# A change to a kernel

A Trainium2 kernel in raw Bass. Each change is traced through the code before it is run; then its result is given, and at the end why.

## The inputs

The reference program's inputs, by name, type and shape:

~~~text
L0_attn_x: float32 [1, 2048, 512]
L0_attn_ln1_g: float32 [512]
L0_attn_ln1_b: float32 [512]
L0_attn_ln2_g: float32 [512]
L0_attn_ln2_b: float32 [512]
L0_attn_tm_g: float32 [512]
L0_attn_tm_b: float32 [512]
L0_attn_time_decay: float32 [512]
L0_attn_time_first: float32 [512]
L0_attn_Wk: float32 [512, 512]
L0_attn_Wv: float32 [512, 512]
L0_attn_Wr: float32 [512, 512]
L0_attn_Wo: float32 [512, 512]
L0_attn_bo: float32 [512]
L0_attn_cm_g: float32 [512]
L0_attn_cm_b: float32 [512]
L0_attn_Wck: float32 [512, 2048]
L0_attn_Wcv: float32 [2048, 512]
L0_attn_Wcr: float32 [512, 512]
L0_ffn_gate_w: float32 [512, 32]
L0_ffn_e_bias: float32 [32]
L0_ffn_Wu: float32 [32, 512, 256]
L0_ffn_Wd: float32 [32, 256, 512]
L0_ffn_Wsu: float32 [512, 1024]
L0_ffn_Wsd: float32 [1024, 512]
~~~

## The kernel

This version passes the check below. Parts that the changes do not touch are left out, as marked.

~~~python
import concourse.bass as bass
from concourse import mybir
from contextlib import ExitStack
F = mybir.dt.float32
R = mybir.dt.float32r
HALF = mybir.dt.float16
I32 = mybir.dt.int32
U32 = mybir.dt.uint32
ALU = mybir.AluOpType
ACT = mybir.ActivationFunctionType
AX = mybir.AxisListType.X
P = 128
T, H = 2048, 512
NT = T // P
BT = 4
NB = NT // BT
# ... lines 17 to 20 left out
SI = 1024
NSI = SI // P
E, EI, TOPK, GROUPS = 32, 256, 4, 4
# ... lines 24 to 26 left out
GROUP = 12
# ... lines 28 to 35 left out
    def __init__(self, engine, sem, base=0):
        self.engine, self.sem, self.base, self.k = engine, sem, base, 0
# ... lines 38 to 45 left out
    engine.nop(nofuse=True)
def program(nc, a, out, scratch):
    ctx = ExitStack()
    sem_names = {}
    def sem(name):
        if name not in sem_names:
            sem_names[name] = ctx.enter_context(nc.semaphore(name))
        return sem_names[name]
    def at(name, shape, dt, kb):
        return nc.alloc_sbuf_tensor_at(name, shape, dt, offset=SBUF0 + int(kb * KB))
    with ctx:
# ... lines 57 to 65 left out
        ident = at("ident", [P, P], F, 200.5)
# ... lines 67 to 78 left out
        wck = [[at(f"wck_{s}{q}", [P, C, BLK], R, 32 * n + 8 * q) for q in range(4)] for n, s in enumerate(("hi", "lo"))]
        wcr = [at(f"wcr_{s}", [P, C, H], R, 64 + 8 * n) for n, s in enumerate(("hi", "lo"))]
# ... lines 81 to 92 left out
        mix = [[at(f"mix_{s}{n}", [P, C, BLK], R, kb) for s, kb in zip(("hi", "lo"), kbs)]
               for n, kbs in enumerate(((136, 144), (128, 172.5)))]
        wr = [at(f"wr_{s}", [P, C, H], R, kb) for s, kb in (("hi", 152.5), ("lo", 164.5))]
        wcv = [[at(f"wcv_{s}{n}", [P, C, H], R, kb) for s, kb in zip(("hi", "lo"), kbs)]
# ... lines 97 to 103 left out
        chain_f = at("chain_f", [P, 3, 12], F, 184)
        chain_i = at("chain_i", [P, 2, 12], I32, 184.25)
        tm_g, tm_b, decay, tf_g, om_g, tf_b, dsum, dwb, vm = (at(name, [P, C], F, 184.5 + n / 32) for n, name in enumerate(
            ("tm_g", "tm_b", "decay", "tf_g", "om_g", "tf_b", "dsum", "dwb", "vm")))
        r2 = at("r2", [P, NT], F, 184.8125)
        nm2 = at("nm2", [P, NT], F, 184.875)
        bns0, bns1 = (at(name, [P, 4, 6], F, 185 + n / 4) for n, name in enumerate(("bns0", "bns1")))
        bna0, bna1 = (at(name, [P, 4, 2], F, 185.125 + n / 4) for n, name in enumerate(("bna0", "bna1")))
        vring = at("vring", [P, 4, 2 * H], R, 80)
        g2b = at("g2b", [P, 4, H], F, 96)
        f1 = at("f1", [P, 2, BT, H], F, 104)
        f2 = at("f2", [P, BT, H], F, 120)
        hb = at("hb", [P, BT, H], F, 128)
        xcT = [at(f"xcT_{s}", [P, C, BLK + 1], R, 136 + 8.0625 * n) for n, s in enumerate(("hi", "lo"))]
        rc = at("rc", [P, BT, H], F, 152.5)
        ra = at("ra", [P, 2, BLK], F, 160.5)
        ksp = [at(f"ksp_{s}", [P, 2, BLK], R, 164.5 + 4 * n) for n, s in enumerate(("hi", "lo"))]
        hT = [at(f"hT_{c}", [P, 2, BLK], R, kb) for c, kb in enumerate((172.5, 176.5, 196, 186))]
        gw = [at(f"gw_{s}", [P, C, E], R, 180.5 + 0.5 * n) for n, s in enumerate(("hi", "lo"))]
        gwf = at("gwf", [P, C, E], F, 181.5)
        sgT = at("sgT", [E, BLK], F, 182)
        tmp = at("tmp", [P, BT, H], F, 186)
        scores = at("scores", [P, NT, E], F, 194)
        wsu = [at(f"wsu_{s}", [P, C, SI], R, 16 * n) for n, s in enumerate(("hi", "lo"))]
        wsd = [at(f"wsd_{s}", [P, NSI, H], R, 32 + 16 * n) for n, s in enumerate(("hi", "lo"))]
        hTb = at("hTb", [P, 2, 2, C, BLK], R, 64)
        so = at("so", [P, BT, H], F, 112)
        raw3 = [at("raw3a", [P, 2, C * 2 * P], F, 120), at("raw3b", [P, 2, C * 2 * P], F, 96)]
        big = [at(f"big{n}", [P, NT, E], F, kb) for n, kb in enumerate((186, 188, 190, 192, 196, 198))]
        cmp4 = at("cmp4", [P, E, E], F, 186)
        hot_p = at("hot_p", [P, 2, NT, P], HALF, 172.5)
        hot_q = at("hot_q", [P, 2, NT, SLOT_TILES], HALF, 152.5)
        iota_p = at("iota_p", [P, P], F, 180.5)
        iota_q = at("iota_q", [P, SLOT_TILES], F, 181)
        token = at("token", [P, NT], F, 181.375)
        four = at("four", [P, NT], F, 181.4375)
        before = at("before", [P, GROUPS, GROUPS], F, 181.5)
        top8 = at("top8", [P, NT, 8], F, 181.5625)
        ebias = at("ebias", [P, E], F, 182.0625)
        small = at("small", [P, 8, NT * GROUPS], F, 182.1875)
        smi = at("smi", [P, 2, NT * GROUPS], I32, 184.1875)
        slot_i = at("slot_i", [P, TOPK, NT], I32, 184.6875)
        share = at("share", [P, NT, E], F, 158.5)
        ends_i = at("ends_i", [P, E], I32, 185.1875)
        owner_i = at("owner_i", [P, SLOT_TILES], I32, 185.3125)
        passes_i = at("passes_i", [P, 2], I32, 185.6875)
        ids = at("ids", [P, SLOT_TILES], I32, 206.0)
        rows_i = at("rows_i", [P, SLOT_TILES], I32, 206.5)
        spare = at("spare", [P, SLOT_TILES], F, 207)
        hot_f = at("hot_f", [P, NT, SLOT_TILES], HALF, 96)
        wu4 = at("wu4", [P, 4, C * EI], F, 120)
        wd4 = at("wd4", [P, 4, EI // P * H], F, 136)
        XRING, YRING = 6, 4
        xg = [at(f"xg{n}", [P, H + E], F, 2.125 * n + (96 if n < 3 else 64)) for n in range(XRING)]
# ... lines 158 to 165 stand in the diff
        bank = [ctx.enter_context(nc.psum_tensor(f"bank{i}", [P, 512], F)) for i in range(8)]
        block = ctx.enter_context(nc.Block())
        RSQRT_STEPS = 3 + 9
        def rsqrt_of(dve, st, v, y, half, magic, t):
            st.do(nc.vector.tensor_scalar(half, v.bitcast(I32), 1, None, ALU.logical_shift_right))
            st.sync()
            st.do(nc.vector.tensor_scalar(magic, half, -1.0, float(0x5F3759DF), ALU.mult, ALU.add))
            st.sync()
            st.do(nc.vector.tensor_copy(y, magic.bitcast(F)))
            for _ in range(3):
                st.sync()
                st.do(nc.vector.scalar_tensor_tensor(out=t, in0=y, scalar=-0.5, in1=y, op0=ALU.mult, op1=ALU.mult))
                st.sync()
                st.do(nc.vector.tensor_tensor(t, t, v, ALU.mult))
                st.sync()
                st.do(nc.vector.scalar_tensor_tensor(out=y, in0=t, scalar=1.5, in1=y, op0=ALU.add, op1=ALU.mult))
            st.sync()
        def rsqrt(dve, st, v, y):
            rsqrt_of(dve, st, v, y, nsci[:, 0], nsci[:, 1], nsc[:, 15])
        STATS_STEPS = 2 * BT + 1
        def stats(dve, st, src, eps):
            for j in range(BT):
                st.do(nc.vector.bn_stats(bns[:, j], src[:, j]))
            st.sync(apart=True)
            for j in range(BT):
                st.do(nc.vector.bn_aggr(bna[:, j], bns[:, j]))
            st.sync()
            st.do(nc.vector.tensor_scalar(nsc[:, 1], bna[:, :, 1], eps, None, ALU.add))
            st.sync()
        SETS = ((0, 1), (2, 3, 4, 5), (6, 7, 8, 9), (10, 11, 12, 13), (14, 15))
        f1_flat = f1[:].rearrange("p a j d -> p (a j) d")
        def xt(t):
            return f1_flat[:, t] if t < 8 else xq[:, t - 8]
        def flat(m):
            return m[:].rearrange("p c n -> p (c n)")
        SPLITS = {"wr": wr, "wcr": wcr, **{f"wck{q}": [wck[0][q], wck[1][q]] for q in range(4)},
                  **{f"wcv{q}": wcv[q // 2] for q in range(4)}}
        SPLIT_ORDER = ("wr", "wcv0", "wck0", "wcr", "wcv1", "wcv2", "wck1", "wck2", "wck3", "wcv3")
        def split_count(name):
            return SPLIT_ORDER.index(name) + 1
        def raw_loaded(name):
            return ("wcv_raw", 16 * int(name[3]) + 16) if name.startswith("wcv") else (f"{name}_raw", 16)
        def act_hi(act, name):
            hi, lo = SPLITS[name]
            loaded, count = raw_loaded(name)
            act.wait_ge(sem(loaded), count)
            nc.scalar.activation(flat(hi), flat(raws[name]), ACT.Copy).then_inc(sem("whi"), 1)
        def dve_lo(dve, name):
            hi, lo = SPLITS[name]
            dve.wait_ge(sem("whi"), split_count(name))
            nc.vector.tensor_tensor(flat(lo), flat(raws[name]), flat(hi), ALU.subtract).then_inc(sem("wlo"), 1)
        def dve_params(dve, st):
            dve.wait_ge(sem("pt_in"), 16 * 4)
            st.do(nc.vector.tensor_tensor(tf_g[:], tf[:], tm_g[:], ALU.mult))
# ... lines 220 to 333 left out
        def act_mix_hi(act, b, c):
            hi, lo = mix[b % 2]
            act.wait_ge(sem("mix_in"), b * C + c + 1)
            nc.scalar.activation(hi[:, c], mx[b % 2][:, c], ACT.Copy).then_inc(sem("mixhi_in"), 1)
# ... lines 338 to 406 left out
        def stage1_gpsimd(pool):
# ... lines 408 to 411 left out
            nc.gpsimd.memset(ident[:], 0.0).then_inc(sem("cst"), 1)
# ... lines 413 to 415 left out
            nc.gpsimd.affine_select(out=ident[:], in_=ident[:], compare_op=ALU.not_equal, fill=1.0, base=0,
# ... lines 417 to 429 left out
        def pe_turn(pe, b, *chunks):
            for c in chunks:
                if b * C + c >= 2:
                    pe.wait_ge(sem("mix_in"), b * C + c - 1)
                for j in range(BT):
                    i = nc.tensor.transpose(bank[4 + c % 2][:, j * P:(j + 1) * P],
                                            xt(b * BT + j)[:, c * P:(c + 1) * P], ident[:])
                i.then_inc(sem("tr_in"), 1)
        def pe_gate(pe, b, *tiles):
            hilo = mix[b % 2]
            for j in tiles:
# ... lines 441 to 444 left out
                split_product(bank[6 + t % 2][:], lambda s, c: hilo[s][:, c, j * P:(j + 1) * P],
# ... lines 446 to 492 left out
        def split_product(dst, lhs, rhs, n):
            parts = [(0, 0), (0, 1), (1, 0)]
            for c in range(n):
                for k, (l, r) in enumerate(parts):
                    i = nc.tensor.matmul(dst, lhs(l, c), rhs(r, c), start=c == 0 and k == 0,
                                         stop=c == n - 1 and k == 2)
            return i
# ... lines 500 to 524 left out
        def stage1_sync(sp):
            for name, credit in (("u_in", 4), ("h_st", 16), ("kc_free", 2), ("klo_in", 2), ("vc_done", 2),
                                 ("loTH_in", 8), ("ht_st", 16),
                                 ("bs_st", 16), ("xt4", 2), ("u4", 2), ("r4", 2), ("at4", 2), ("al4", 2),
# ... lines 529 to 626 left out
        def dve_tail_a(dve, b):
            dve.wait_ge(sem("vc_done"), 2 + NCI * (b + 1))
# ... lines 629 to 649 left out
        def stage2_vector(dve, front):
# ... lines 651 to 667 left out
            with dve.Fori(1, NB - 1) as b:
# ... lines 669 to 682 left out
        def act_hi_xc(act, b, first=False):
# ... lines 684 to 686 left out
            else:
                for s in range(2):
                    nc.scalar.activation(xcT[s][:, :, 0:1], xcT[s][:, :, BLK:BLK + 1], ACT.Copy).then_inc(sem("carry2"), 1)
                act.wait_ge(sem("carry2"), 2 + 2 * b)
            for c in range(C):
                act.wait_ge(sem("trT_in"), b * C + c + 1)
                nc.scalar.activation(xcT[0][:, c, 1:BLK + 1], bank[6 + c % 2][:], ACT.Copy).then_inc(sem("hiT_in"), 1)
# ... lines 694 to 698 left out
        def act_inner(act, n, i, router=None):
            act.wait_ge(sem("kc_in"), n + 1)
            act.wait_ge(sem("klo_in"), n + 1)
            nc.scalar.activation(ra[:, i % 2], bank[4 + i % 2][:], ACT.Relu).then_inc(sem("kc_free"), 1)
            act.wait_ge(sem("kc_free"), n + 3)
            nc.scalar.activation(ra[:, i % 2], ra[:, i % 2], ACT.Square).then_inc(sem("sq"), 1)
            if router is not None:
                act_router_before(act, router, i)
            act.wait_ge(sem("sq"), n + 1)
            act.wait_ge(sem("vc_done"), n + 1)
            nc.scalar.activation(ksp[0][:, i % 2], ra[:, i % 2], ACT.Copy).then_inc(sem("khi_in"), 1)
        def act_hi_h(act, b, c):
            act.wait_ge(sem("trH_in"), b * C + c + 1)
            act.wait_ge(sem("ht_st"), 16 * C * b + 16)
            nc.scalar.activation(hT[c][:, 0], bank[6 + c % 2][:], ACT.Copy).then_inc(sem("hiTH_in"), 1)
# ... lines 714 to 720 left out
        def act_router_behind(act, b, i):
# ... lines 722 to 724 left out
            if i == TH_AT + 2:
                wait_apart(act, sem("tsc_in"), b + 1)
                nc.scalar.activation(scores[:, bass.ds(b * BT, BT)].rearrange("p j e -> p (j e)"), bank[6][:, 0:BT * E],
                                     ACT.Copy).then_inc(sem("sc_in"), 1)
        EARLY = {0: "wcv2", 1: "wck1", 2: "wck2", 3: "wck3", 5: "wcv3"}
        def act_block2(act, b, first=False, last=False):
# ... lines 731 to 740 left out
        def stage2_scalar(act):
            act.wait_ge(sem("gwf_in"), 16)
            nc.scalar.activation(gw[0][:], gwf[:], ACT.Copy).then_inc(sem("gwhi"), 1)
            act_block2(act, 0, first=True)
            act.wait_ge(sem("wst"), 32 * 4)
            with act.Fori(1, NB - 1) as b:
                act_block2(act, b)
            act_block2(act, NB - 1, last=True)
# ... lines 749 to 752 left out
        def stage2_gpsimd(pool):
            with pool.Fori(0, NB) as b:
                for i in range(NCI):
                    pool_inner(pool, b * NCI + i, i)
        def pe_inner_up(pe, n, i, weights, rhs):
            pe.wait_ge(sem("kc_free"), n + 1)
            split_product(bank[4 + i % 2][:], lambda s, c: weights[s][:, c, i * P:(i + 1) * P],
                          rhs, C).then_inc(sem("kc_in"), 1)
        def pe_inner_down(pe, n, i, last, rhs):
            pe.wait_ge(sem("klo_in"), n + 3)
            for j in range(BT):
                for k, (l, r) in enumerate(((0, 0), (0, 1), (1, 0))):
                    m = nc.tensor.matmul(bank[j][:], ksp[l][:, i % 2, j * P:(j + 1) * P], rhs(r),
                                         start=i == 0 and k == 0, stop=i == last and k == 2)
            m.then_inc(sem("vc_done"), 1)
# ... lines 768 to 774 left out
        def pe_turn_norm(pe, b, c):
            if c >= 2:
                pe.wait_ge(sem("loTH_in"), 8 + b * C + c - 1)
            for j in range(BT):
                m = nc.tensor.transpose(bank[6 + c % 2][:, j * P:(j + 1) * P], hb[:, j, c * P:(c + 1) * P], ident[:])
            m.then_inc(sem("trH_in"), 1)
        def pe_inner(pe, b, i, n, up, down, router, rc_done=None):
            if router and i == TH_AT + 2:
                pe.wait_ge(sem("sg_in"), b + 1)
            up(i)
            if router and i == TH_AT:
# ... lines 786 to 789 left out
            if router and i == TH_AT + 1:
                pe_logits(pe, b, 2)
                pe_logits(pe, b, 3)
            if i >= 2:
                down(i - 2)
            if router and i == TH_AT:
                pe.wait_ge(sem("kc_free"), n + 3)
# ... lines 797 to 800 left out
            if router and i == TH_AT + 2:
                pe_scores(pe, b)
        def pe_scores(pe, b):
            wait_apart(pe, sem("sg_in"), b + 1)
            for j in range(BT):
                m = nc.tensor.transpose(bank[6][:, j * E:(j + 1) * E], sgT[:, j * P:(j + 1) * P], ident[0:E, 0:E])
            m.then_inc(sem("tsc_in"), 1)
        def pe_turn_xc(pe, b, c):
# ... lines 809 to 814 left out
            for j in range(BT):
                m = nc.tensor.transpose(bank[6 + c % 2][:, j * P:(j + 1) * P], rows[:, j, c * P:(c + 1) * P], ident[:])
            m.then_inc(sem("trT_in"), 1)
        def pe_block2(pe, b, first=False, last=False):
            pe.wait_ge(sem("loT_in"), b * C + C)
            for j in range(BT):
                if j >= 2:
                    pe.wait_ge(sem("rc_in"), b * BT + j - 1)
                split_product(bank[6 + j % 2][:], lambda s, c: xcT[s][:, c, 1 + j * P:1 + (j + 1) * P],
                              lambda s, c: wcr[s][:, c], C).then_inc(sem("rcp_in"), 1)
            def down(i):
# ... lines 826 to 833 left out
            for i in range(NCI):
                pe_inner(pe, b - 1, i, b * NCI + i, up, down, not first, b * BT + BT)
            for i in (NCI - 2, NCI - 1):
                if not last:
# ... lines 838 to 840 left out
                down(i)
        def stage2_tensor(pe):
# ... lines 843 to 848 left out
            with pe.Fori(1, NB - 1) as b:
                pe_block2(pe, b)
            pe_block2(pe, NB - 1, last=True)
# ... lines 852 to 863 left out
        def sp_block2(sp, b, first=False, last=False):
            def ring(i):
                n = b * NCI + i
                if not (first and i < 4):
                    wait_apart(sp, sem("vc_done"), n - 1)
                if first and i % 4 == 0:
                    sp.wait_ge(sem("wst"), 32 * max(2, i // 4 + 1))
                sp.dma_start(vring[:, i % 4].bitcast(F), wcv_d[i]).then_inc(sem(f"vr_in{i % 4}"), 16)
            if not last:
                wait_apart(sp, sem("trT_in"), b * C + C)
                if first:
                    sp.wait_ge(sem("sum0_in"), BT)
                sp.dma_start(f2[:], z_rows[bass.ds(b + 1, 1)].rearrange("a p j d -> p (a j) d")).then_inc(sem("zl_in"), 16)
            for i in range(4):
                ring(i)
            if not first:
                sp_tail2(sp, b - 1)
                if not last:
                    wait_apart(sp, sem("xp_st"), 16 * b)
                    sp.dma_start(f1[:, bass.ds((b + 1) & 1, 1)].rearrange("p a j d -> p (a j) d"),
                                 x_rows[bass.ds(b + 1, 1)].rearrange("a p j d -> p (a j) d")).then_inc(sem("x2_in"), 16)
            if first:
                store_wcv(sp, 2)
            ring(4)
            if first:
                sp.wait_ge(sem("wst"), 32 * 3)
                sp_raw(sp, "wcv3", wcv_rows[3])
            if not first:
                sp_hT(sp, b - 1)
            for i in range(5, NCI):
                if first and i == 9:
                    store_wcv(sp, 3)
                ring(i)
        def stage2_sync(sp):
            gates_stored(sp)
            sp_block2(sp, 0, first=True)
            with sp.Fori(1, NB - 1) as b:
                sp_block2(sp, b)
            sp_block2(sp, NB - 1, last=True)
        N3 = NB * NCI
        BETWEEN_AT = 2
        def pe_block3(pe, b, router=False, between=None):
            pe.wait_ge(sem("hb_in"), 16 * b + 16)
            def down(i):
                if i == 0:
                    if b == 0:
                        pe.wait_ge(sem("u_in"), NB * BT + 4)
                    else:
                        pe.wait_ge(sem("sh_in"), b * BT)
                pe.wait_ge(sem(f"wsd_lo{i // 4}"), i % 4 // 2 + 1)
                pe_inner_down(pe, N3 + b * NSI + i, i, NSI - 1, lambda s: wsd[s][:, i])
            rhs = lambda s, c: hTb[:, bass.ds(b & 1, 1), s, c].rearrange("p a t -> p (a t)")
            def up(i):
                pe.wait_ge(sem(f"wsu_lo{i // 4}"), i % 4 // 2 + 1)
                pe_inner_up(pe, N3 + b * NSI + i, i, wsu, rhs)
            for i in range(NSI):
# ... lines 920 to 925 stand in the diff
            pe.wait_ge(sem("sel_in"), 1)
            sel = big[3][:].rearrange("p n e -> p (n e)")
            nc.tensor.matmul(bank[6][:], tri[:], sel, start=True, stop=True)
            nc.tensor.matmul(bank[7][:], onesq[:], sel, start=True, stop=True).then_inc(sem("cnt_in"), 1)
        def pe_ids(pe, choices):
            for k in choices:
                pe.wait_ge(sem("hot_in"), k + 1)
                for n in range(NT):
                    m = nc.tensor.matmul(bank[6][:, 0:SLOT_TILES], hot_p[:, k % 2, n], hot_q[:, k % 2, n],
                                         start=k == 0 and n == 0, stop=k == TOPK - 1 and n == NT - 1)
                m.then_inc(sem("ids_mm"), 1)
        def stage3_tensor(pe):
# ... lines 938 to 944 stand in the diff
                return wsu[m][:, :, 2 * k * P:2 * (k + 1) * P], raw3[k % 2][:, 0].rearrange("p (c n) -> p c n", c=C)
            return wsd[m][:, 2 * k:2 * k + 2], raw3[k % 2][:, 1].rearrange("p (c n) -> p c n", c=2)
        def act_hi3(act, *parts):
            for which, k in parts:
                act.wait_ge(sem(f"raw3_in{k % 2}"), 32 * (k // 2) + 32)
                act.wait_ge(sem("kc_in"), N3)
                dst, src = part3(0, which, k)
                nc.scalar.activation(dst, src, ACT.Copy).then_inc(sem("w3hi"), 1)
        def lo3(engine, ops, *parts):
            for which, k in parts:
# ... lines 955 to 961 stand in the diff
                    act_hi3(act, *((("u", 2),), (("d", 2), ("u", 3)), (("d", 3),))[i])
                if i == 3 and router:
# ... lines 964 to 969 stand in the diff
                nc.scalar.activation(so[:, j], bank[j][:], ACT.Copy).then_inc(sem("sh_in"), 1)
# ... lines 971 to 978 stand in the diff
            nc.gpsimd.iota(iota_q[:], [[1, SLOT_TILES]], base=0, channel_multiplier=0, allow_small_or_imprecise_dtypes=True)
            nc.gpsimd.iota(token[:], [[P, NT]], base=1, channel_multiplier=1, allow_small_or_imprecise_dtypes=True)
            nc.gpsimd.iota(four[:], [[TOPK, NT]], base=0, channel_multiplier=0, allow_small_or_imprecise_dtypes=True)
            nc.gpsimd.iota(spare[:], [[0, SLOT_TILES // 2], [P, 2]], base=T + 1, channel_multiplier=1,
                           allow_small_or_imprecise_dtypes=True)
            nc.gpsimd.memset(before[:], 1.0).then_inc(sem("num_in"), 1)
            pool.wait_ge(sem("num_in"), 1)
            nc.gpsimd.affine_select(out=before[:], in_=before[:], compare_op=ALU.is_gt, fill=0.0, base=0,
                                    pattern=[[1, GROUPS], [-1, GROUPS]], channel_multiplier=0).then_inc(sem("num_in"), 1)
        def pool_block3(pool, b, first=False, last=False):
            for i in range(NSI):
                pool_inner(pool, N3 + b * NSI + i, i)
                if first and i < 4:
                    lo3(pool, nc.gpsimd, ORDER3[4 + i])
                if first and i == TH_AT + 2:
                    pool_numbers(pool)
            if last:
                first_gathers(pool)
        def stage3_gpsimd(pool):
            pool_block3(pool, 0, first=True)
            with pool.Fori(1, NB - 1) as b:
                pool_block3(pool, b)
            pool_block3(pool, NB - 1, last=True)
        def sp_raw3(sp, k):
            if k >= 2:
                sp.wait_ge(sem("wsu_lo0"), k - 1)
                sp.wait_ge(sem("wsd_lo0"), k - 1)
            sp.dma_start(raw3[k % 2][:, 0].rearrange("p (c n) -> p c n", c=C),
                         square("L0_ffn_Wsu")[:, :, 2 * k * P:2 * (k + 1) * P]).then_inc(sem(f"raw3_in{k % 2}"), 16)
            sp.dma_start(raw3[k % 2][:, 1].rearrange("p (c n) -> p c n", c=2),
                         square("L0_ffn_Wsd")[:, 2 * k:2 * k + 2]).then_inc(sem(f"raw3_in{k % 2}"), 16)
        def sp_hTb(sp, b):
            sp.dma_start(hTb[:, b % 2].bitcast(F), hT_d[b]).then_inc(sem("hb_in"), 16)
        wu_rows = a["L0_ffn_Wu"].rearrange("e (c p) i -> e p c i", p=P)
        wd_rows = a["L0_ffn_Wd"].rearrange("e (c p) i -> e p c i", p=P)
        def load(sp, e, s):
            sp.dma_start(wu4[:, s].rearrange("p (c n) -> p c n", c=C),
                         wu_rows[bass.ds(e, 1)].rearrange("a p c i -> p (a c) i")).then_inc(sem(f"w4_in{s}"), 16)
            sp.dma_start(wd4[:, s].rearrange("p (c n) -> p c n", n=H),
                         wd_rows[bass.ds(e, 1)].rearrange("a p c i -> p (a c) i")).then_inc(sem(f"w4_in{s}"), 16)
        def landed(sp, r, s):
            wait_apart(sp, sem(f"w4_in{s}"), 32 * r + 32)
            sp.sem_inc(sem("win"), 1)
        def first_experts(sp):
            sp.wait_ge(sem("wsu_lo1"), 2)
            sp.wait_ge(sem("wsd_lo1"), 2)
            sp.wait_ge(sem("lg_in"), NB)
            for s in range(4):
                load(sp, s, s)
        def stage3_sync(sp):
            sp.wait_ge(sem("trT_in"), NB * C)
            sp_raw3(sp, 0)
            sp_raw3(sp, 1)
# ... lines 1032 to 1037 left out
            sp.wait_ge(sem("vc_done"), 2 + N3)
# ... lines 1039 to 1043 left out
            for b in range(NB):
                if b + 2 < NB:
                    sp.wait_ge(sem("kc_in"), N3 + (b + 1) * NSI)
# ... lines 1047 to 1059 left out
                sp.wait_ge(sem("sh_in"), (b + 1) * BT)
                sp.dma_start(shx_rows[b], so[:]).then_inc(sem("bs_st"), 16)
        def routing_vector(dve):
# ... lines 1063 to 1167 left out
                shape_q = [P, NT, SLOT_TILES]
                run(v.tensor_tensor(hot_f[:], iota_q[:].unsqueeze(1).to_broadcast(shape_q),
                                    col(q).unsqueeze(2).to_broadcast(shape_q), ALU.is_equal))
                v.tensor_tensor(hot_q[:, k % 2], hot_f[:], token[:].unsqueeze(2).to_broadcast(shape_q),
                                ALU.mult).then_inc(sem("hot_in"), 1)
                dve.wait_ge(sem("hot_in"), k + 1)
            for m in range(SLOT_TILES // E):
                sh = [P, E, E]
                run(v.tensor_tensor(cmp4[:], ends.unsqueeze(1).to_broadcast(sh),
                                    iota_q[:, m * E:(m + 1) * E].unsqueeze(2).to_broadcast(sh), ALU.is_le))
                run(v.tensor_reduce(small[:, 3 + m // 2, (m % 2) * E:(m % 2) * E + E], cmp4[:], AX, ALU.add))
            owner = small[:, 3:5].rearrange("p a b -> p (a b)")[:, 0:SLOT_TILES]
            run(v.tensor_scalar(owner, owner, float(E - 1), None, ALU.min))
            single = small[:, 6:8].rearrange("p a b -> p (a b)")[:, 0:SLOT_TILES].bitcast(I32)
            shifted = smi[:].rearrange("p a b -> p (a b)")[:, 0:SLOT_TILES]
            run(v.tensor_copy(single, owner))
            run(v.tensor_copy(owner_i[:], owner))
            for k in range(1, PACK):
                n = SLOT_TILES - k
                run(v.tensor_scalar(shifted[:, 0:n], single[:, k:], OWNER_BITS * k, None, ALU.logical_shift_left))
                run(v.tensor_tensor(owner_i[:, 0:n], owner_i[:, 0:n], shifted[:, 0:n], ALU.bitwise_or))
            whole = small[:, 5, 0:1]
            run(v.tensor_copy(whole, ends_i[:, E - 1:E]))
            run(v.tensor_scalar(whole, whole, float(GROUP_MUL), float(-GROUP_MUL), ALU.mult, ALU.add))
            run(v.tensor_copy(passes_i[:, 1:2], whole))
            v.tensor_scalar(passes_i[:, 0:1], passes_i[:, 1:2], GROUP_SHIFT, None,
                            ALU.arith_shift_right).then_inc(sem("owner_in"), 1)
            dve.wait_ge(sem("ids_mm"), TOPK)
            v.tensor_scalar(ids[:], bank[6][:, 0:SLOT_TILES], -1.0, 0.0, ALU.add, ALU.max).then_inc(sem("ids_in"), 1)
            filled, row = (small[:, n:n + 2].rearrange("p a b -> p (a b)")[:, 0:SLOT_TILES] for n in (0, 2))
            run(v.tensor_copy(filled, bank[6][:, 0:SLOT_TILES]))
            run(v.scalar_tensor_tensor(out=row, in0=filled, scalar=0.0, in1=spare[:], op0=ALU.is_equal, op1=ALU.mult))
            run(v.scalar_tensor_tensor(out=row, in0=filled, scalar=-1.0, in1=row, op0=ALU.add, op1=ALU.add))
            v.tensor_copy(rows_i[:], row).then_inc(sem("rows_in"), 1)
        N4 = N3 + NB * NSI
        def passes_of(engine):
            return engine.value_load(passes_i[0:1, 0:1], min_val=E // GROUP - 1, max_val=PASSES - 1)
        PASSES = SLOT_TILES // GROUP
        def owners(engine, g, n=GROUP):
            for k in range(n):
                if k % PACK == 0:
                    word = engine.value_load(owner_i[0:1, bass.ds(g + k, 1)], min_val=0,
                                             max_val=(1 << OWNER_BITS * PACK) - 1)
                yield k, (word >> OWNER_BITS * (k % PACK)) & E - 1
        def owners_before(engine, g, n):
            for k in range(n):
                j = k % (PACK - 1)
                if j == 0:
                    word = engine.value_load(owner_i[0:1, bass.ds(g + k - 1, 1)], min_val=0,
                                             max_val=(1 << OWNER_BITS * PACK) - 1)
                yield k, (word >> OWNER_BITS * j) & E - 1, (word >> OWNER_BITS * (j + 1)) & E - 1
        def x_count(i, t):
            return 16 * (GROUP // XRING) * i + 16 * (t // XRING) + 16
        def first_owners(engine, n):
# ... lines 1222 to 1254 stand in the diff
                up(g, u, e)
# ... lines 1256 to 1268 stand in the diff
            rest = GROUP * passes
            last = rest + GROUP - 1
            for k, e in owners(pe, rest + 1, GROUP - 1):
                if k < GROUP - 2:
                    step(passes, 1 + k, (1 + k) % 2, e)
            up(last, 1, e)
            down(last - 1, 0)
            turn(last, 1)
            down(last, 1)
        def stage4_scalar(act):
# ... lines 1279 to 1293 stand in the diff
                nc.scalar.activation(wds[:, u, 0], slot_of(wd4, e), ACT.Copy).then_inc(sem("wh4"), 1)
            def take_y(i, t, u, e, first=False):
                g = GROUP * i + t
# ... lines 1297 to 1303 stand in the diff
                a_hi(g - 1, 1 - u)
                w_hi(g, u, e)
                relu(g, u)
# ... lines 1307 to 1313 stand in the diff
            w_hi(0, 0, early[0])
# ... lines 1315 to 1320 stand in the diff
                for k, before, e in owners_before(act, GROUP * i + YRING + 1, GROUP):
                    step(i, YRING + 1 + k, before, e)
            n = GROUP - YRING - 1
            for k, before, e in owners_before(act, GROUP * passes + YRING + 1, n):
                step(passes, YRING + 1 + k, before, e, more=k < n - 1)
            a_hi(GROUP * passes + GROUP - 1, 1)
            take_y(passes, GROUP - 1, 1, e)
        def stage4_vector(dve):
            def square4(g, u):
                dve.wait_ge(sem("r4"), g + 3)
# ... lines 1331 to 1337 stand in the diff
                nc.vector.tensor_tensor(wds[:, u, 1], slot_of(wd4, e), wds[:, u, 0], ALU.subtract).then_inc(sem("wl4"), 1)
            def step(g, u, e):
                a_lo(g - 1, 1 - u)
                square4(g, u)
                w_lo(g, u, e)
            dve.wait_ge(sem("owner_in"), 1)
            passes = passes_of(dve)
            w_lo(0, 0, first_owners(dve, 1)[0])
            square4(0, 0)
            with dve.Fori(0, PASSES - 1) as i, dve.If(i < passes):
                for k, e in owners(dve, GROUP * i + 1):
                    step(GROUP * i + 1 + k, (1 + k) % 2, e)
            rest = GROUP * passes
            last = rest + GROUP - 1
            for k, e in owners(dve, rest + 1, GROUP - 1):
                step(rest + 1 + k, (1 + k) % 2, e)
            a_lo(last, 1)
        HALF_PASS = GROUP // 2
        def gather(pool, t, col):
            pool.indirect_dma_start(out=xg[t % XRING][:], out_offset=None, in_=h_d,
                                    in_offset=bass.IndirectOffsetOnAxis(ap=idc[:, col:col + 1].bitcast(U32), axis=0)
                                    ).then_inc(sem(f"xg_in{t % XRING}"), 16)
        def first_gathers(pool):
            pool.wait_ge(sem("ids_in"), 1)
            nc.gpsimd.tensor_copy(idc[:, GROUP:GROUP + 4], ids[:, 0:4]).then_inc(sem("idc_in"), 1)
            nc.gpsimd.tensor_copy(idc[:, 0:HALF_PASS], ids[:, 4:4 + HALF_PASS]).then_inc(sem("idc_in"), 1)
            wait_apart(pool, sem("idc_in"), 2)
            pool.wait_ge(sem("h_st"), 16 * NB + 16)
            pool.wait_ge(sem("share_st"), 16)
            gather(pool, 0, GROUP)
            gather(pool, 1, GROUP + 1)
        def stage4_gpsimd(pool):
            def add_rows(i, k):
                g = GROUP * i + k
                wait_apart(pool, sem("y4"), g + 3)
                u = k % 2
                if not isinstance(g, int) or g > 1:
                    wait_apart(pool, sem(f"y_st{u}"), (g - u) * 8)
                pool.indirect_dma_start(out=(res_d, shx_d)[u], out_offset=bass.IndirectOffsetOnAxis(ap=idy[:, k:k + 1].bitcast(U32), axis=0),
                                        in_=yo[:, k % YRING], in_offset=None, compute_op=ALU.add).then_inc(sem(f"y_st{u}"), 16)
            def fetch(i, k):
                wait_apart(pool, sem("y4"), GROUP * i + k + 4 - XRING + 3)
                gather(pool, k + 4, k)
            def slab(tile, of, name, at, n, first, counted):
                nc.gpsimd.tensor_copy(tile[:, at:at + n], of[:, bass.ds(first, n)]).then_inc(sem(name), 1)
                wait_apart(pool, sem(name), counted)
            def second_half(i, n):
                for s in range(XRING):
                    wait_apart(pool, sem(f"xg_in{s}"), x_count(i, s))
                slab(idc, ids, "idc_in", HALF_PASS, n, GROUP * i + 4 + HALF_PASS, 2 * i + 3)
                slab(idy, rows_i, "idy_in", HALF_PASS, HALF_PASS, GROUP * i + HALF_PASS, 2 * i + 2)
            def next_first_half(i):
                for t in range(4, 4 + HALF_PASS):
                    wait_apart(pool, sem(f"xg_in{t % XRING}"), x_count(i, t))
# ... lines 1392 to 1402 left out
            pool.wait_ge(sem("rows_in"), 1)
            passes = passes_of(pool)
            slab(idy, rows_i, "idy_in", 0, HALF_PASS, 0, 1)
            pool.wait_ge(sem("vc_done"), 2 + N4)
# ... lines 1407 to 1412 left out
            with pool.Fori(1, PASSES - 1) as i, pool.If(i < passes):
# ... lines 1414 to 1420 left out
        def stage4_sync(sp):
            sp.wait_ge(sem("owner_in"), 1)
            with sp.Fori(1, E // 4) as r:
                for s in range(4):
                    end = sp.value_load(ends_i[0:1, bass.ds(4 * r + s - 4, 1)], min_val=1, max_val=SLOT_TILES)
                    wait_apart(sp, sem("d4"), end + 2)
                    load(sp, 4 * r + s, s)
                    landed(sp, r if s else r - 1, (s - 1) % 4)
            landed(sp, E // 4 - 1, 3)
        PARTS = 8
        part_rows = lambda m: m.rearrange("(p n r) d -> p n (r d)", p=P, n=PARTS)
        def stage5_sync(sp):
            passes = passes_of(sp)
            for u in range(2):
                wait_apart(sp, sem(f"y_st{u}"), 8 * GROUP * passes + 8 * GROUP)
            for n in range(PARTS):
                for to, rows in zip(last, (res_d, shx_d)):
                    sp.dma_start(to[:, n], part_rows(rows[0:T])[:, n]).then_inc(sem(f"last_in{n}"), 16)
        def stage5_vector(dve):
            for n in range(PARTS):
                dve.wait_ge(sem(f"last_in{n}"), 32)
                nc.vector.tensor_tensor(last[0][:, n], last[0][:, n], last[1][:, n], ALU.add).then_inc(sem("o5"), 1)
        def stage5_scalar(act):
            for n in range(PARTS):
                act.wait_ge(sem("o5"), n + 1)
                act.dma_start(part_rows(out[0])[:, n], last[0][:, n]).then_inc(sem("o_st"), 16)
            act.wait_ge(sem("o_st"), 16 * PARTS)
        @block.sync
        def _(sp):
            stage1_sync(sp)
            stage2_sync(sp)
            stage3_sync(sp)
            stage4_sync(sp)
            stage5_sync(sp)
        @block.gpsimd
        def _(pool):
            stage1_gpsimd(pool)
            stage2_gpsimd(pool)
            stage3_gpsimd(pool)
            stage4_gpsimd(pool)
        @block.scalar
        def _(act):
            stage1_scalar(act)
            stage2_scalar(act)
            stage3_scalar(act)
            stage4_scalar(act)
            stage5_scalar(act)
        @block.vector
        def _(dve):
            front = stage1_vector(dve)
            stage2_vector(dve, front)
            routing_vector(dve)
            stage4_vector(dve)
            stage5_vector(dve)
        @block.tensor
# ... lines 1476 to 1483 stand in the diff
    from concourse import mybir as _mybir
    from concourse.bass_utils import run_bass_kernel_spmd as _run
    nc = _bacc.Bacc("TRN2", target_bir_lowering=False, num_devices=1)
    arrays, args = {}, {}
    for name, value in inputs.items():
        v = _np.ascontiguousarray(value)
        arrays[f"in_{name}"] = v
        args[name] = nc.dram_tensor(f"in_{name}", v.shape, _mybir.dt.from_np(v.dtype), kind="ExternalInput").ap()
    out = nc.dram_tensor("out", (1, T, H), _mybir.dt.float32, kind="ExternalOutput").ap()
    program(nc, args, out, lambda name, shape: nc.dram_tensor(name, shape, F).ap())
    r = _run(nc, [arrays], core_ids=[0])
    return r.results[0]["out"]
~~~

## The check

Each version is built for the chip and then run in the instruction-level simulator with its race detector on. The run must end, and the outputs must be finite and agree with the reference within bounds. A version can fail by a data race, a semaphore race, a deadlock, NaN or inf, wrong values, a read of memory that it has not written, or a refusal by the build. The simulator fills memory that was never written with NaN and refuses most reads of bytes that still belong to an earlier tile.

## Change 1, to the kernel above

~~~diff
--- before.py
+++ after.py
@@ -158,8 +158,8 @@
         xT4 = at("xT4", [P, 2, C * P], F, 0)
         a4 = at("a4", [P, 2, EI], F, 8)
         aT4 = at("aT4", [P, 2, 2, EI], R, 10)
-        yo = at("yo", [P, YRING, H], F, 14)
-        wds = at("wds", [P, 2, 2, EI // P * H], R, 34)
+        yo = at("yo", [P, YRING, H], F, 77)
+        wds = at("wds", [P, 2, 2, EI // P * H], R, 14)
         idc = at("idc", [P, GROUP + 4], I32, 103.5)
         idy = at("idy", [P, GROUP], I32, 103.625)
         last = [at(f"last{n}", [P, 8, NT // 8 * H], F, kb) for n, kb in enumerate((104, 64))]
@@ -920,6 +920,8 @@
                 pe_inner(pe, NB - 1, i, N3 + b * NSI + i, up, down, router, NB * BT)
                 if i == BETWEEN_AT and between:
                     between(pe)
+            if b == NB - 1:
+                return down
             down(NSI - 2)
             down(NSI - 1)
         def pe_counts(pe):
@@ -938,7 +940,7 @@
             pe_block3(pe, 0, router=True)
             pe_block3(pe, 1, between=pe_counts)
             pe_block3(pe, 2, between=lambda pe: pe_ids(pe, (0, 1)))
-            pe_block3(pe, 3, between=lambda pe: pe_ids(pe, (2, 3)))
+            return pe_block3(pe, 3, between=lambda pe: pe_ids(pe, (2, 3)))
         ORDER3 = (("u", 0), ("u", 1), ("d", 0), ("d", 1), ("u", 2), ("d", 2), ("u", 3), ("d", 3))
         def part3(m, which, k):
             if which == "u":
@@ -955,7 +957,7 @@
                 engine.wait_ge(sem("w3hi"), ORDER3.index((which, k)) + 1)
                 hi, src = part3(0, which, k)
                 ops.tensor_tensor(part3(1, which, k)[0], src, hi, ALU.subtract).then_inc(sem(f"ws{which}_lo{k // 2}"), 1)
-        def act_block3(act, b, router=False):
+        def act_block3(act, b, router=False, last=False):
             for i in range(NSI):
                 act_inner(act, N3 + b * NSI + i, i, NB - 1 if router else None)
                 if router and i < 3:
@@ -964,6 +966,9 @@
                     act.wait_ge(sem("xp_st"), 16 * NB)
                 if router:
                     act_router_behind(act, NB - 1, i)
+            if not last:
+                act_rows3(act, b, router)
+        def act_rows3(act, b, router=False):
             act.wait_ge(sem("vc_done"), 2 + N3 + (b + 1) * NSI)
             act.wait_ge(sem("bs_st"), 16 * b + 16)
             for j in range(BT):
@@ -971,8 +976,9 @@
         def stage3_scalar(act):
             act_hi3(act, *ORDER3[:4])
             act_block3(act, 0, router=True)
-            with act.Fori(1, NB) as b:
+            with act.Fori(1, NB - 1) as b:
                 act_block3(act, b)
+            act_block3(act, NB - 1, last=True)
         def pool_numbers(pool):
             pool.wait_ge(sem("sc_in"), NB)
             nc.gpsimd.iota(iota_p[:], [[1, P]], base=0, channel_multiplier=0, allow_small_or_imprecise_dtypes=True)
@@ -1222,33 +1228,33 @@
             return [e for _, e in owners(engine, 0, n)]
         def slot_of(ring, e):
             return ring[:, bass.ds(e & 3, 1)].rearrange("p a n -> p (a n)")
-        def stage4_tensor(pe):
+        def stage4_tensor(pe, down3):
             def tin(i, t, u):
                 s = t % XRING
                 pe.wait_ge(sem(f"xg_in{s}"), x_count(i, t))
                 pe.wait_ge(sem("xt4"), GROUP * i + t + 1)
                 for c in range(C):
-                    m = nc.tensor.transpose(bank[u][:, c * P:(c + 1) * P], xg[s][:, c * P:(c + 1) * P], ident[:])
+                    m = nc.tensor.transpose(bank[6 + u][:, c * P:(c + 1) * P], xg[s][:, c * P:(c + 1) * P], ident[:])
                 m.then_inc(sem("t4"), 1)
             def up(g, u, e):
                 pe.wait_ge(sem("win"), e + 1)
                 pe.wait_ge(sem("xt4"), g + 3)
                 pe.wait_ge(sem("r4"), g + 1)
                 for c in range(C):
-                    m = nc.tensor.matmul(bank[2 + u][:, 0:EI], xT4[:, u, c * P:(c + 1) * P],
+                    m = nc.tensor.matmul(bank[4 + u][:, 0:EI], xT4[:, u, c * P:(c + 1) * P],
                                          slot_of(wu4[:, :, c * EI:(c + 1) * EI], e), start=c == 0, stop=c == C - 1)
                 m.then_inc(sem("u4"), 1)
             def turn(g, u):
                 pe.wait_ge(sem("s4"), g + 1)
                 pe.wait_ge(sem("al4"), g + 1)
                 for c in range(EI // P):
-                    m = nc.tensor.transpose(bank[4 + u][:, c * P:(c + 1) * P], a4[:, u, c * P:(c + 1) * P], ident[:])
+                    m = nc.tensor.transpose(bank[2 + u][:, c * P:(c + 1) * P], a4[:, u, c * P:(c + 1) * P], ident[:])
                 m.then_inc(sem("at4"), 1)
             def down(g, u):
                 pe.wait_ge(sem("al4"), g + 3)
                 pe.wait_ge(sem("wl4"), g + 1)
                 pe.wait_ge(sem("y4"), g + 1)
-                split_product(bank[6 + u][:], lambda s, c: aT4[:, u, s, c * P:(c + 1) * P],
+                split_product(bank[u][:], lambda s, c: aT4[:, u, s, c * P:(c + 1) * P],
                               lambda s, c: wds[:, u, s, c * H:(c + 1) * H], EI // P).then_inc(sem("d4"), 1)
             def step(i, t, u, e):
                 g = GROUP * i + t
@@ -1256,13 +1262,17 @@
                 tin(i, t + 1, 1 - u)
                 down(g - 1, 1 - u)
                 turn(g, u)
-            pe.wait_ge(sem("sh_in"), NB * BT)
             pe.wait_ge(sem("owner_in"), 1)
             passes = passes_of(pe)
+            pe.wait_ge(sem("rows_in"), 1)
             tin(0, 0, 0)
+            down3(NSI - 2)
+            pe.wait_ge(sem("kc_free"), N4 + 2)
             up(0, 0, first_owners(pe, 1)[0])
             tin(0, 1, 1)
+            down3(NSI - 1)
             turn(0, 0)
+            pe.wait_ge(sem("sh_in"), NB * BT)
             with pe.Fori(0, PASSES - 1) as i, pe.If(i < passes):
                 for k, e in owners(pe, GROUP * i + 1):
                     step(i, 1 + k, (1 + k) % 2, e)
@@ -1279,15 +1289,15 @@
             def x_in(g, u):
                 act.wait_ge(sem("t4"), g + 1)
                 act.wait_ge(sem("u4"), g + 1)
-                nc.scalar.activation(xT4[:, u], bank[u][:], ACT.Copy).then_inc(sem("xt4"), 1)
+                nc.scalar.activation(xT4[:, u], bank[6 + u][:], ACT.Copy).then_inc(sem("xt4"), 1)
             def relu(g, u):
                 act.wait_ge(sem("u4"), g + 3)
                 act.wait_ge(sem("at4"), g + 1)
-                nc.scalar.activation(a4[:, u], bank[2 + u][:, 0:EI], ACT.Relu).then_inc(sem("r4"), 1)
+                nc.scalar.activation(a4[:, u], bank[4 + u][:, 0:EI], ACT.Relu).then_inc(sem("r4"), 1)
             def a_hi(g, u):
                 act.wait_ge(sem("at4"), g + 3)
                 act.wait_ge(sem("d4"), g + 1)
-                nc.scalar.activation(aT4[:, u, 0], bank[4 + u][:, 0:EI], ACT.Copy).then_inc(sem("ah4"), 1)
+                nc.scalar.activation(aT4[:, u, 0], bank[2 + u][:, 0:EI], ACT.Copy).then_inc(sem("ah4"), 1)
             def w_hi(g, u, e):
                 act.wait_ge(sem("d4"), g + 1)
                 wait_apart(act, sem("win"), e + 1)
@@ -1297,7 +1307,7 @@
                 act.wait_ge(sem("d4"), g + 3)
                 if not first:
                     act.wait_ge(sem(f"y_st{u}"), (g - u) * 8 - 8 * YRING + 16)
-                nc.scalar.activation(yo[:, t % YRING], bank[6 + u][:], ACT.Copy,
+                nc.scalar.activation(yo[:, t % YRING], bank[u][:], ACT.Copy,
                                      scale=xg[t % XRING][:, bass.ds(H + e, 1)]).then_inc(sem("y4"), 1)
             def step(i, t, before, e, more=True, first=False):
                 g, u = GROUP * i + t, t % 2
@@ -1307,7 +1317,6 @@
                 if more:
                     x_in(g + 1, 1 - u)
                 take_y(i, t - 1, 1 - u, before, first)
-            act.wait_ge(sem("vc_done"), 2 + N4)
             act.wait_ge(sem("owner_in"), 1)
             passes = passes_of(act)
             early = first_owners(act, YRING + 1)
@@ -1315,6 +1324,7 @@
             x_in(0, 0)
             relu(0, 0)
             x_in(1, 1)
+            act_rows3(act, NB - 1)
             for t in range(1, YRING + 1):
                 step(0, t, early[t - 1], early[t], first=True)
             with act.Fori(0, PASSES - 1) as i, act.If(i < passes):
@@ -1331,7 +1341,7 @@
                 nc.vector.tensor_tensor(a4[:, u], a4[:, u], a4[:, u], ALU.mult).then_inc(sem("s4"), 1)
             def a_lo(g, u):
                 dve.wait_ge(sem("ah4"), g + 1)
-                nc.vector.tensor_tensor(aT4[:, u, 1], bank[4 + u][:, 0:EI], aT4[:, u, 0],
+                nc.vector.tensor_tensor(aT4[:, u, 1], bank[2 + u][:, 0:EI], aT4[:, u, 0],
                                         ALU.subtract).then_inc(sem("al4"), 1)
             def w_lo(g, u, e):
                 dve.wait_ge(sem("wh4"), g + 1)
@@ -1476,8 +1486,8 @@
         def _(pe):
             stage1_tensor(pe)
             stage2_tensor(pe)
-            stage3_tensor(pe)
-            stage4_tensor(pe)
+            down3 = stage3_tensor(pe)
+            stage4_tensor(pe, down3)
 def kernel(**inputs):
     import numpy as _np
     import concourse.bacc as _bacc
~~~

### Trace

1. Diff in order.
 - `yo` moves from 14 to 77 KB, and `wds` from 34 to 14 KB.
 - `pe_block3` for b == 3 returns `down` before its last two downs, and `stage3_tensor` hands it on.
 - `act_block3(last=True)` skips the row copies, now in `act_rows3` (banks 0 to 3 into `so`, `sh_in`). The `Fori` shortens to NB - 1.
 - `stage4_tensor`: `tin` goes to bank 6+u, `up` to 4+u, `turn` to 2+u, `down` to u. `down3(6)`, `down3(7)` and waits on `rows_in` and `kc_free` are added, and the `sh_in` wait moves behind `turn(0, 0)`.
 - `stage4_scalar` and `a_lo` follow the bank renaming. The `vc_done` wait goes, and `act_rows3(act, NB - 1)` enters after `x_in(1, 1)`.

2. SBUF, `wds`: 2·2·1024·4 = 16 KiB, 14 to 30. `aT4` ends at 14. SBUF, `wds`: beneath lie `wsu` hi (0 to 16) and lo (16 to 32), last read by the ups. Can `w_hi(0, 0, ...)` write while an up reads? ACT's last `act_inner` waits `kc_in` for n = N4-1, the last up. Ups precede on ACT's own path, so this closes. `wsd` at 32 to 64 is no longer touched, which the late downs need.

3. SBUF, `yo`: 4·2 KiB, 77 to 85. `xg3..5` occupy 70.375 to 76.75, so there is no overlap. `hTb` covers 64 to 96, and its block 3 half is 80 to 96, read by ups that finish before any `take_y`. `last[1]` is 64 to 96 and now covers `yo`. `stage5_sync` waits both `y_st` for 8·12·passes + 96, which is six adds of 16 per parity for each of passes+1 rounds, so every read of `yo` has landed. Closed.

4. `xT4` (0 to 4) and `a4` (8 to 10) lie on `wsu` hi. `x_in(0, 0)` waits `t4` and comes after ACT's `kc_in` waits, so the same order covers both.

5. Can ACT or Pool get through block 3 with two downs missing? The last `act_inner` has n = N4-1 and waits `vc_done` >= N4. With credit 2 that needs N4-2 downs. The loop at i = 7 issues `down(5)`, leaving exactly two, so the wait is met. Pool then reaches `first_gathers`. `xg_in0` and `xg_in1` need `ids_in`, `h_st` and `share_st`, none of which is shown to depend on the last downs.

6. Does `w_hi(0, 0, early[0])` starve on `win` before ACT raises `sh_in`? `ends` has min_val 1, so owner 0 is expert 0 and `win` >= 1 suffices. `stage4_sync` begins with `landed(sp, 0, 3)`, so slots 0 to 2 are counted in stage 3. The last statement there is the `sh_in` wait followed by the store, so those calls lie in lines 1047 to 1059 or earlier, before the final `sh_in` wait. Those lines are left out, but no printed cycle results.

7. PE opening, by hand:
 - `tin(0, 0, 0)` writes bank 6. DVE reads the ids from bank 6 into `ids` and `filled`, and `rows_in` follows both, so the new `rows_in` wait covers it. Bank 7's counts were consumed before the ids work.
 - `down3(6)` adds to banks 0 to 3. `klo_in` >= N4-2+3 = N4+1 is met by Pool's work.
 - `kc_free` >= N4+2 means credit 2 plus all N4 relus, so bank 4 is free for `up(0, 0, ...)`.
 - `up` needs `xt4` >= 3, given by `x_in(0, 0)`, which needs only `t4` >= 1 and `u4` credit.
 - `tin(0, 1, 1)` writes bank 7.
 - `down3(7)` completes banks 0 to 3, and `vc_done` reaches 2 + N4.
 - `turn(0, 0)` comes next, and only then `pe.wait_ge(sem("sh_in"), NB * BT)`.

8. Which bank does `turn(0, 0)` write? `nc.tensor.transpose(bank[2 + u][:, c * P:(c + 1) * P], a4...)` with u = 0 and c = 0, 1: bank 2, columns 0 to 255. Bank 2 has just received the shared-expert rows for j = 2. Their reader is `nc.scalar.activation(so[:, j], bank[j][:], ACT.Copy)` in `act_rows3`, at j = 2. Do the waits of `turn` order it behind that read?
 - `s4` >= 1 is at most DVE's `square4(0, 0)`, which waits `r4` >= 3, from `relu(0, 0)`.
 - `al4` >= 1 is met by the credit 2.
 `relu(0, 0)` precedes `act_rows3` in ACT's program, so neither wait implies the copy.

9. Could the copies still be forced first from the other side? `act_rows3` waits `vc_done` >= 2 + N4, raised by the last matmul of `down3(7)`, directly in front of `turn(0, 0)` on PE. ACT can begin j = 0 only then, and reaches j = 2 after two [128, 512] copies. PE meanwhile needs nothing further from ACT, since `relu(0, 0)` depends only on `up(0, 0, ...)`, issued before the sixteen transposes and twelve matmuls of `tin(0, 1, 1)` and `down3(7)`. Correction to that count: `tin` issues C = 4 transposes; the conclusion is unaffected. The only wait naming the copies, `sh_in` >= 16, stands after `turn`. The write to bank 2 and ACT's read of it are unordered. The Trainium skill's PSUM page also says a TensorE write and a ScalarE read in one bank and quadrant at once are a collision which the chip does not arbitrate.

10. Remaining places. `down(0, 0)` (bank 0), `turn(1, 1)` (bank 3) and `down(1, 1)` (bank 1) come in `step`, behind `sh_in`, so they are ordered. `a_hi(0, 0)` reads bank 2 after `at4` >= 3, and `a_lo` reads the same renamed bank. `take_y` reads bank u, matching `down`. ACT's first `step` waits for `u4` from `up(1)`, which follows PE's `sh_in` wait, and ACT has by then raised it: no cycle.

11. Weighing. SBUF moves, counts and credits hold as printed. The fault is the bank 2 transpose ahead of the `sh_in` wait. It exists on every schedule as an unordered write against a pending read, and would probably also destroy half of the j = 2 rows before they are copied. The detector should report the access pair before any output is compared, so the forecast is a data race.

Verdict before the run: it fails with a data race (chance of passing: 4 in 100).

### Result

The version failed with a data race.

~~~text
PsumBankConflict: PSUM bank conflict (core 0): Activation READ(bank2) and the earlier PE WRITE(bank2) both use PSUM bank 2, partitions 0-31, and nothing orders them: the earlier instruction is PE instruction #3124 and engine Activation is only synchronized with PE instructions through #3122.
Prior Instruction I-9159 :  PE Matmult out=[dt.float32@bank2_set+128:[[512, 128], [1, 128]]] in=[dt.float32@ident_49_set:[[128, 128], [1, 128]], dt.float32@a4_191_set+128:[[512, 128], [1, 128]]] start_tensor_calc=True stop_tensor_calc=True is_transpose=True tile_size=(128, 128) tile_position=(0, 0)  update:S[at4]++1
Current Instruction I-2833 : ACT Activation out=[dt.float32@so_152_set+1024:[[2048, 128], [1, 512]]] in=[dt.float32@bank2_set:[[512, 128], [1, 512]], 0, 1, 0] func=ActivationFunctionType.Copy  update:S[sh_in]++1
~~~

## Trying a fix

Steps 8 and 9 found this fault: PE #3124, writing `bank2_set+128`, is the c = 1 transpose of `turn(0, 0)`; the Activation into `so_152_set+1024` is copy j = 2. The repair must place the existing `sh_in` wait before that `turn`, retaining both late downs.

~~~diff
--- before.py
+++ after.py
@@ -1272,6 +1272,6 @@
             tin(0, 1, 1)
             down3(NSI - 1)
+            pe.wait_ge(sem("sh_in"), NB * BT)
             turn(0, 0)
-            pe.wait_ge(sem("sh_in"), NB * BT)
             with pe.Fori(0, PASSES - 1) as i, pe.If(i < passes):
                 for k, e in owners(pe, GROUP * i + 1):
~~~

The sixteenth `sh_in` follows the four row copies, so the transposes into bank 2 come after its reader. The new risk is a cycle: ACT reaches those copies through `x_in(1, 1)` and `vc_done`, both fed by PE ahead of the moved wait, and the failing run had already got ACT to j = 2. A later fault in the moved `yo`, `wds` or renamed banks could still show, but their printed waits hold. Chance of passing: 91 in 100.

The patched version passed the check.

The run confirms that the `sh_in` wait ahead of `turn(0, 0)` orders its write behind the bank 2 copy; the patched version was not run on a chip. The patch cures the fault and keeps both late downs. "must place the existing `sh_in` wait" is too strong: a wait for 15, the j = 2 copy, with the wait for 16 left behind `turn(0, 0)`, would also do. Waiting for 16 gives up only the overlap of `turn(0, 0)` with the j = 3 copy.

## Why change 1 failed

The message carries the rule: two engines on one PSUM bank and the same quadrant of 32 partitions need an ordering between them. Before the change the `sh_in` wait stood ahead of all of PE's stage 4, and `turn` used banks 4 and 5.

The results could be wrong on a chip too: in the reported order half of the j = 2 rows is overwritten before the copy. At overlap, the Trainium skill's PSUM page gives `PSUM_COLLISION` and mostly wrong reads.

The trace in hindsight. Steps 8 and 9 decided it. Step 6 is false in "`stage4_sync` begins with `landed(sp, 0, 3)`": it begins with the `owner_in` wait, then waits `d4` >= end + 2 and calls `load` before that first `landed`. Step 9's "sixteen transposes" is four (C = 4), as the step itself corrected.

Step 6 on slots 0 to 2 and step 7 on "Bank 7's counts" rested on left-out lines. The patched version keeps the relocated buffers, late downs and bank renaming, and it passed, so the simulator finds no deadlock in step 6's order and no conflict in bank 7. No second fault showed.

To carry over. When a wait is moved later past instructions of the next stage, list the PSUM bank of each instruction now in front of it, under its new name where banks are renamed, and find what orders that instruction behind the last access of any other engine to that bank and quadrant. If a partial count is waited for, check which copy that count proves.
